# A change to a kernel

A Trainium2 kernel in raw Bass. Each change is traced through the code before it is run; then its result is given, and at the end why.

## The inputs

From the reference program:

~~~python
kernel_name = 'mk_conv_attn_hybrid_d2_conv_nhwc384_0b9d5f'
~~~

The reference program's inputs, by name, type and shape:

~~~text
x: float32 [8, 32, 32, 384]
L0_conv_qkv_w: float32 [384, 1152]
L0_conv_qkv_b: float32 [1152]
L0_conv_proj_w: float32 [384, 384]
L0_conv_proj_b: float32 [384]
L0_conv_rel_pos_h: float32 [63, 64]
L0_conv_rel_pos_w: float32 [63, 64]
L1_attn_Wq: float32 [384, 384]
L1_attn_Wk: float32 [384, 384]
L1_attn_Wv: float32 [384, 384]
L1_attn_Wo: float32 [384, 384]
L1_attn_bo: float32 [384]
L1_ffn_c_fc_1: float32 [1536, 32]
L1_ffn_c_fc_2: float32 [1, 12]
L1_ffn_c_proj_1: float32 [32, 1536]
L1_ffn_c_proj_2: float32 [12, 1]
~~~

## The kernel

This version passes the check below. Parts that the changes do not touch are left out, as marked.

~~~python
from contextlib import ExitStack
import concourse.bass as bass
from concourse import mybir
F32 = mybir.dt.float32
F16 = mybir.dt.float16
BF16 = mybir.dt.bfloat16
ALU = mybir.AluOpType
ACT = mybir.ActivationFunctionType
AX = mybir.AxisListType
P = 128
IMG = 32
T = IMG * IMG
NT = T // P
C = 384
NC_ = C // P
# ... lines 16 to 18 left out
BANK = 512
# ... lines 20 to 22 left out
NF = FF // P
FA, FB = 32, 12
# ... lines 25 to 50 left out
def allocate(nc, ctx, m):
    def sb(name, shape, dt):
        return ctx.enter_context(nc.sbuf_tensor(name, shape, dt))
# ... lines 54 to 64 left out
    m.c1 = sb("c1", [3 * FA, FF], F16)
    m.cp = sb("cp", [P, NF, FA], F32)
    m.cf2 = sb("cf2", [P, FB], F32)
    m.f2sum = sb("f2sum", [P, 1], F32)
    m.cp2 = sb("cp2", [P, FB], F32)
    m.spread = sb("spread", [P, FA], F32)
# ... lines 71 to 77 left out
    m.x = sb("x", [P, NT, C], F32)
    m.hT = sb("hT", [P, NC_, T], F16)
    m.lT = sb("lT", [P, NC_, T], F16)
    m.o = sb("o", [P, NT, C], F32)
    m.qa = sb("qa", [P, NH, T], F16)
    m.qb = sb("qb", [P, NH, T], F16)
    m.qc = sb("qc", [P, NH, T], F16)
    m.ka0 = sb("ka0", [P, NH, T], F16)
    m.kc = sb("kc", [P, NH, T], F16)
    m.v = sb("v", [P, NT, NH, VW], F16)
    m.p32 = sb("p32", [P, RING, 2, BANK], F32)
    m.ph = sb("ph", [P, RING, 2, BANK], F16)
    m.pl = sb("pl", [P, RING, 2, BANK], F16)
    m.stats = sb("stats", [P, NT, 6], F32)
    m.mv = sb("mv", [P, NT, 2], F32)
    m.gstats = sb("gstats", [P, 2, 6], F32)
    m.gmv = sb("gmv", [P, NC_, 2], F32)
    m.small = sb("small", [P, 6, NT], F32)
    m.ln = sb("ln", [P, 3, NT], F32)
    m.rowt = sb("rowt", [NT, P], F16)
# ... lines 98 to 103 stand in the diff
    def __init__(self, nc, ctx, m, d, norm, qkv, stored):
        self.nc, self.m, self.d, self.norm, self.qkv, self.stored = nc, m, d, norm, qkv, stored
        held = m.p32[:, :, :, :].rearrange("p a b c -> p (a b c)")[:, 0:9 * C].rearrange("p (n a b) -> p n a b", n=3, a=3)
        self.stage = [held[:, 0], held[:, 1], held[:, 2], m.x[:, 0:3, :], m.x[:, 3:6, :]]
        self.pieces = []
        w0 = d.qkv_w.rearrange("(k p) n -> p k n", p=P)
        for k in range(NC_):
            self.pieces.append((w0[:, k, :].rearrange("p (a b) -> p a b", a=3), m.wqkv_hi[0][:, k, :].rearrange("p (a b) -> p a b", a=3),
                                m.wqkv_lo[0][:, k, :].rearrange("p (a b) -> p a b", a=3)))
        for i, w in enumerate((d.wq, d.wk, d.wv)):
            self.pieces.append((w.rearrange("(k p) n -> p k n", p=P), m.wqkv_hi[1][:, :, i * C:(i + 1) * C], m.wqkv_lo[1][:, :, i * C:(i + 1) * C]))
        for n, w in enumerate((d.proj_w, d.wo)):
            self.pieces.append((w.rearrange("(k p) n -> p k n", p=P), m.wo_hi[n][:, :, :], m.wo_lo[n][:, :, :]))
        self.rel2 = m.ph[:, 0, :, :].rearrange("p a b -> p (a b)").bitcast(F32)[0:NREL, 0:4 * HD].rearrange("p (a b) -> p a b", a=4)
        self.anti = m.ph[:, 1, :, :].rearrange("p a b -> p (a b)").bitcast(F32)[0:NREL, 0:NREL]
        self.c1in = m.pl[:, 0, :, :].rearrange("p a b -> p (a b)").bitcast(F32)[:, 0:NF * FA].rearrange("p (a b) -> p a b", a=NF)
        self.cpin = m.o[0:FA, 0:4, :].rearrange("p a b -> p (a b)")
        self.relf = m.pl[:, 1, :, :].rearrange("p a b -> p (a b)").bitcast(F32)[:, 0:2 * NREL].rearrange("p (a b) -> p a b", a=2)
        self.loads = [ctx.enter_context(nc.semaphore(f"const_load{i}")) for i in range(self.NS)]
        names = ("ffn_in", "first_in", "rel_in", "biases_in", "hi_done", "lo_done", "ident_made", "group_made", "anti_made", "bv_made", "ka_made", "made",
# ... lines 124 to 139 left out
    def weight_high(self, act, i):
        _, hi, _ = self.pieces[i]
        act.wait_ge(self.loads[i % self.NS], 16 * (i // self.NS + 1))
        self.nc.scalar.activation(hi, self.stage[i % self.NS], ACT.Copy).then_inc(self.s["hi_done"], 1)
    def weight_low(self, dve, i):
        _, hi, lo = self.pieces[i]
        dve.wait_ge(self.s["hi_done"], i + 1)
        self.nc.vector.tensor_tensor(lo, self.stage[i % self.NS], hi, ALU.subtract).then_inc(self.s["lo_done"], 1)
    def scalar(self, act):
        nc, m, d, s, norm, qkv = self.nc, self.m, self.d, self.s, self.norm, self.qkv
# ... lines 150 to 157 left out
        nc.scalar.activation(m.cp[:, :, :], m.ps[:, 7, 0:NF * FA].rearrange("p (a b) -> p a b", a=NF), ACT.Copy).then_inc(s["cp_out"], 1)
# ... lines 159 to 163 left out
        for r in range(2):
            nc.scalar.activation(m.c1[r * FA:(r + 1) * FA, :], m.ps[0:FA, 1:4, :].rearrange("p a b -> p (a b)"), ACT.Copy).then_inc(s["c1_hi"], 1)
        act.wait_ge(s["biases_in"], 16 * 6)
        for i in range(2 * NPAIR):
            for parity in range(2):
                qkv.pair_high(act, i, (parity,))
# ... lines 170 to 176 left out
    def vector(self, dve):
        nc, m, s, norm, qkv = self.nc, self.m, self.s, self.norm, self.qkv
# ... lines 179 to 214 left out
        nc.vector.tensor_tensor(m.c1[2 * FA:3 * FA, :], m.ps[0:FA, 1:4, :].rearrange("p a b -> p (a b)"), m.c1[0:FA, :], ALU.subtract).then_inc(s["c1_lo"], 1)
# ... lines 216 to 230 left out
        nc.vector.reduce_sum(m.f2sum[:, :], m.cf2[:, :], AX.X).then_inc(s["const_dve"], 1)
        for i in range(4, len(self.pieces)):
            self.weight_low(dve, i)
    def gpsimd(self, pool):
        nc, m, s, norm, qkv = self.nc, self.m, self.s, self.norm, self.qkv
# ... lines 236 to 268 left out
        for n in range(0, 2 * NC_, 2):
            norm.low(pool, n)
# ... lines 271 to 276 left out
        for j in range(4):
            carve(m.spread[j * FA:(j + 1) * FA, :], ALU.not_equal, 1.0, 0, [[-1, FA]], 1, "filled" if j < 3 else "made")
        for i in range(NPAIR):
            pool.wait_ge(qkv.s["lo"], qkv.s.at("lo", 2 * i + 2))
# ... lines 281 to 284 left out
    def tensor(self, pe):
        nc, m, s, norm, qkv = self.nc, self.m, self.s, self.norm, self.qkv
# ... lines 287 to 291 left out
        for i in range(NF):
            nc.tensor.transpose(m.ps[:, 7, i * FA:(i + 1) * FA], self.cpin[:, i * P:(i + 1) * P], m.ident[0:FA, 0:FA]).then_inc(s["cp_mm"], 1)
# ... lines 294 to 302 left out
        for i in range(NF):
            nc.tensor.transpose(m.ps[0:FA, 1 + i // 4, (i % 4) * P:(i % 4 + 1) * P], self.c1in[:, i, :], m.ident[:, :]).then_inc(s["c1_mm"], 1)
        pe.wait_ge(s["lo_done"], NC_)
        for i in range(2 * NPAIR):
# ... lines 307 to 312 left out
            qkv.pair_products(pe, i, channel_ready=norm.ready if i == 0 else None)
# ... lines 314 to 328 left out
    def at(self, name, n):
        return self.image * self.each[name] + n
# ... lines 331 to 334 left out
class Norm:
    COUNTS = dict(transposed=6, copied=6, stats=6, agg=3, mean_mm=1, mean_out=1, dev=2, dev2=1, var_mm=1, var_eps=1, rstd=1, shift=1,
                  normed=6, hi=6, lo=6)
# ... lines 338 to 343 left out
        c, hf = n // 2, n % 2
        return self.m.xin[:, 4 * hf:4 * hf + 4, c * P:(c + 1) * P]
    def transposes(self, pe, n, bank):
        c, hf = n // 2, n % 2
        for t in range(4 * hf, 4 * hf + 4):
            mm = self.nc.tensor.transpose(self.m.ps[:, bank, (t % 4) * P:(t % 4 + 1) * P], self.m.xin[:, t, c * P:(c + 1) * P], self.m.ident[:, :])
        return mm
    def copy(self, act, n, bank):
        self.nc.scalar.activation(self.unit(n), tiles(self.m.ps[:, bank, :]), ACT.Copy).then_inc(self.s["copied"], 1)
    def stats(self, dve, n, bank):
        return self.nc.vector.bn_stats(self.m.gstats[:, n % 2, :], self.m.ps[:, bank, :])
# ... lines 355 to 357 left out
    def average(self, pe, bank, value):
        for i in range(NC_):
            near = [k for k in range(NC_) if abs(k - i) <= 1]
            for k in near:
                mm = self.nc.tensor.matmul(self.m.ps[:, bank, i:i + 1], self.m.group[:, k, i * P:(i + 1) * P], value(k),
                                           start=(k == near[0]), stop=(k == near[-1]))
        return mm
    def means(self, pe, bank):
        pe.wait_ge(self.s["agg"], self.s.at("agg", NC_))
        return self.average(pe, bank, lambda k: self.m.gmv[:, k, 0:1])
    def mean_out(self, dve, bank):
        return self.nc.vector.tensor_copy(self.mean_g, self.m.ps[:, bank, 0:NC_])
# ... lines 370 to 376 left out
    def variances(self, pe, bank):
        pe.wait_ge(self.s["dev2"], self.s.at("dev2", 1))
        return self.average(pe, bank, lambda k: self.tvar[:, k:k + 1])
    def eps(self, dve, bank):
        return self.nc.vector.tensor_scalar(self.veps, self.m.ps[:, bank, 0:NC_], 1e-5, None, ALU.add)
# ... lines 382 to 386 left out
    def normalise(self, act, n):
# ... lines 388 to 390 left out
        if n >= 2:
            act.wait_ge(s["lo"], s.at("lo", n - 1))
        self.nc.scalar.activation(tiles(self.held(n)), self.unit(n), ACT.Identity, scale=self.rstd[:, c:c + 1],
                                  bias=self.shift[:, c:c + 1]).then_inc(s["normed"], 1)
    def high(self, act, n):
        c, hf = n // 2, n % 2
        act.wait_ge(self.s["normed"], self.s.at("normed", n + 1))
        self.nc.scalar.activation(self.m.xin_hi(c, 4 * hf, 4 * hf + 4), tiles(self.held(n)), ACT.Copy).then_inc(self.s["hi"], 1)
    def low(self, pool, n):
        c, hf = n // 2, n % 2
        half = slice(4 * hf, 4 * hf + 4)
        pool.wait_ge(self.s["hi"], self.s.at("hi", n + 1))
        self.nc.gpsimd.tensor_tensor(self.m.xin_lo(c, 4 * hf, 4 * hf + 4), tiles(self.held(n)), self.m.xin_hi(c, 4 * hf, 4 * hf + 4),
                                     ALU.subtract).then_inc(self.s["lo"], 1)
class FirstNorm(Norm):
    COUNTS = dict(Norm.COUNTS, lo=3, lo_dve=3)
    def held(self, n):
        return (self.m.hT, self.m.lT)[n % 2][:, n // 2, :].bitcast(F32)
    def low_wait(self, eng, n):
        name = "lo" if n % 2 == 0 else "lo_dve"
# ... lines 411 to 413 left out
        self.nc.vector.tensor_scalar(tiles(self.held(n)), self.unit(n), self.rstd[:, c:c + 1], self.shift[:, c:c + 1],
                                     ALU.mult, ALU.add).then_inc(self.s["normed"], 1)
    def low(self, pool, n):
        self.subtract(pool, self.nc.gpsimd, n, "lo")
    def low_dve(self, dve, n):
        self.subtract(dve, self.nc.vector, n, "lo_dve")
    def subtract(self, eng, engine, n, name):
        c, hf = n // 2, n % 2
        half = slice(4 * hf, 4 * hf + 4)
        eng.wait_ge(self.s["hi"], self.s.at("hi", n + 1))
        engine.tensor_tensor(self.m.xin_lo(c, 4 * hf, 4 * hf + 4), tiles(self.held(n)), self.m.xin_hi(c, 4 * hf, 4 * hf + 4),
                             ALU.subtract).then_inc(self.s[name], 1)
    def ready(self, pe, c):
        for n in (2 * c, 2 * c + 1):
            self.low_wait(pe, n)
class Projections:
    COUNTS = (dict(mm=6, hi=12, lo=12, turned_hi=6, turned_lo=6, rel_mm=4, rel_hi=16, rel_lo=16, v_mm=8, v32=8, v_lo=8), dict(mm=6, hi=12, lo=12, v_mm=8, v32=8, v_lo=8))
    def __init__(self, nc, m, layer, s):
        self.nc, self.m, self.layer, self.s = nc, m, layer, s
# ... lines 433 to 440 stand in the diff
        return self.m.xin_lo(k, t0, t1) if self.layer == 0 else self.m.lT[:, k, t0 * P:t1 * P]
    def out2(self, i):
        return flat(self.m.ps[:, self.bank[i]:self.bank[i] + 2, :])
    def pair_products(self, pe, i, input_ready=None, part=(0, 2 * 3 * NC_), channel_ready=None):
        nc, m, s = self.nc, self.m, self.s
        if self.before[i] and part[0] == 0:
            pe.wait_ge(s["lo"], s.at("lo", self.before[i]))
        steps = [(w, x, k) for k in range(NC_) for w, x in ((self.wh, self.high), (self.wh, self.low), (self.wl, self.high))]
        if input_ready is None:
            order = [(n, j) for n in range(len(steps)) for j in range(2)]
        else:
            order = [(n, j) for j in range(2) for n in range(len(steps))]
        for n, j in order[part[0]:part[1]]:
            w, x, k = steps[n]
            if input_ready is not None and n % 3 == 0:
                input_ready(pe, j, k)
            if channel_ready is not None and n % 3 == 0 and j == 0:
                channel_ready(pe, k)
            mm = nc.tensor.matmul(m.ps[:, self.bank[i] + j, :], w[:, k, self.order[i] * P:(self.order[i] + 1) * P], x(k, 4 * j, 4 * j + 4),
                                  start=(n == 0), stop=(n == len(steps) - 1))
        if part[1] == len(order):
            mm.then_inc(s["mm"], 1)
    def fill(self, pe, begin, end):
        each = 2 * 3 * NC_
        for i in range(begin // each, (end - 1) // each + 1):
            self.pair_products(pe, i, part=(max(begin - i * each, 0), min(end - i * each, each)))
    def pair_high(self, act, i, heads=(0, 1)):
        nc, m, s = self.nc, self.m, self.s
        act.wait_ge(s["mm"], s.at("mm", i + 1))
        f = self.order[i]
        for e in heads:
            h = 2 * (f % NPAIR) + e
            dst = m.qa if f < NPAIR else self.ka
            if self.layer == 0:
                nc.scalar.activation(dst[own(h), slot(h), :], self.out2(i)[own(h), :], ACT.Identity, bias=m.bqk[own(h), f:f + 1]).then_inc(s["hi"], 1)
            else:
                nc.scalar.activation(dst[own(h), slot(h), :], self.out2(i)[own(h), :], ACT.Copy).then_inc(s["hi"], 1)
    def pair_low(self, dve, i, heads=(0, 1)):
        nc, m, s, layer = self.nc, self.m, self.s, self.layer
        f = self.order[i]
        for e in heads:
# ... lines 482 to 484 left out
            if layer == 0:
# ... lines 486 to 489 left out
            if layer == 0:
# ... lines 491 to 496 left out
            elif layer == 1:
                last = nc.vector.tensor_copy(self.ka[other(h), slot(h), :], src[own(h), slot(h), :])
            last.then_inc(s["lo"], 1)
    def turned(self, part, p, parity):
        src, dst = ((self.m.qa, self.m.hT), (self.m.qb, self.m.lT))[part]
# ... lines 502 to 504 left out
    def turn(self, pool, part, p, parity):
        dst, src = self.turned(part, p, parity)
        self.nc.gpsimd.tensor_scalar(dst, src, 1.0, 0.0, ALU.mult, ALU.add).then_inc(self.s[("turned_hi", "turned_lo")[part]], 1)
    def turn_all(self, pool):
        s = self.s
        for p in range(NPAIR):
            pool.wait_ge(s["lo"], s.at("lo", 2 * p + 2))
            for part in range(2):
                for parity in range(2):
                    self.turn(pool, part, p, parity)
# ... lines 515 to 533 left out
                    b = self.rel_base(parity, axis)
                    o = self.rel_out(n)[b:b + IMG, i, :].rearrange("p (s w) -> p s w", s=NPAIR)
                    x = q[rows, parity * NPAIR:(parity + 1) * NPAIR, :] if axis == 0 else turned[rows, :, :]
                    mm = nc.tensor.matmul(o, r[rows, axis, t0:t0 + IMG], x.rearrange("p s (a b) -> p s a b", a=IMG)[:, :, pos, :],
                                          start=(k == 0), stop=(k == 2), skip_group_check=True)
        mm.then_inc(s["rel_mm"], 1)
    def rel_views(self, r, buf):
        n, parity, axis = r // 4, r // 2 % 2, r % 2
        b = self.rel_base(parity, axis)
        src = self.rel_out(n)[b:b + IMG, :, :].rearrange("p i (s w) -> p i s w", s=NPAIR)
        full = buf[b:b + IMG, parity * NPAIR:(parity + 1) * NPAIR, :].rearrange("p s (h w) -> p s h w", h=IMG)
        if axis == 0:
            return src.rearrange("p i s w -> p s i w"), full[:, :, 8 * n:8 * n + 8, :]
        return src.rearrange("p i s h -> p s h i"), full[:, :, :, 8 * n:8 * n + 8]
    def rel_high(self, act, r):
        act.wait_ge(self.s["rel_mm"], self.s.at("rel_mm", r // 4 + 1))
        src, dst = self.rel_views(r, self.m.qa)
        self.nc.scalar.activation(dst, src, ACT.Copy).then_inc(self.s["rel_hi"], 1)
    def rel_low(self, dve, r):
        dve.wait_ge(self.s["rel_hi"], self.s.at("rel_hi", r + 1))
# ... lines 554 to 560 stand in the diff
        if t >= 2:
# ... lines 562 to 569 stand in the diff
    def v_high(self, act, t):
        nc, m, s = self.nc, self.m, self.s
        act.wait_ge(s["v_mm"], s.at("v_mm", t + 1))
        nc.scalar.activation(m.v[:, t, :, 0:HD], m.ps[:, 6 + t % 2, 0:C].rearrange("p (h d) -> p h d", d=HD), ACT.Copy)
        nc.scalar.activation(m.o[:, t, :], m.ps[:, 6 + t % 2, 0:C], ACT.Copy).then_inc(s["v32"], 1)
    def v_low(self, pool, t):
        pool.wait_ge(self.s["v32"], self.s.at("v32", t + 1))
        self.nc.gpsimd.tensor_tensor(self.m.v[:, t, :, HD + 1:VW], self.m.o[:, t, :].rearrange("p (h d) -> p h d", d=HD), self.m.v[:, t, :, 0:HD],
                                     ALU.subtract).then_inc(self.s["v_lo"], 1)
def flat_tile(ap):
    return ap if len(ap.shape) == 2 else ap.rearrange("p t q -> p (t q)")
class Attention:
    COUNTS = (dict(scores=48, exp=48, hi=48, pl_dve=24, pl_pool=48, pv=48, use=116, free=116, combined=6, row=96, recip=12,
                   out=12, ot_hi=6),
              dict(scores=36, exp=36, hi=36, pl_dve=18, pl_pool=36, pv=36, use=84, free=84, combined=6, row=96, recip=12,
                   out=12, ot_hi=6))
    def __init__(self, nc, m, layer, s, proj, norm=None, next_in=None):
        self.nc, self.m, self.layer, self.s, self.proj, self.norm_, self.next_in = nc, m, layer, s, proj, norm, next_in
        self.ka = m.ka0 if layer == 0 else m.qb
        self.causal = layer == 1
# ... lines 590 to 631 left out
        self.index = {}
        for u in self.prologue + [u for st in steps for u in st] + self.tail:
            self.index[u] = len(self.index)
        assert norm is None and not self.causal or self.COUNTS[layer]["use"] == len(self.index) and self.COUNTS[layer]["scores"] == self.N
        ahead = (4, 5, 0, 1, 2, 3) if self.causal else (4, 5, 2, 3)
        self.banks = [ahead[r % len(ahead)] if r < len(self.prologue) else 4 + r % 2 for r in range(len(self.index))]
        self.last_use = [max((q for q in range(r) if self.banks[q] == self.banks[r]), default=None) for r in range(len(self.index))]
        self.scores_after = [max((q for q, bank in enumerate(self.banks) if bank in (2 * i, 2 * i + 1)), default=None) for i in range(2)]
# ... lines 640 to 648 left out
        hf, _, q0 = self.groups[i % self.NG]
# ... lines 650 to 656 left out
    def bank(self, u):
        return self.banks[self.index[u]]
    def use(self, pe, u):
        nc, m, s, r = self.nc, self.m, self.s, self.index[u]
        if self.last_use[r] is not None:
            pe.wait_ge(s["free"], s.at("free", self.last_use[r] + 1))
        bank = self.bank(u)
        if u[0] == "max":
# ... lines 665 to 668 left out
            if diag:
                nc.tensor.matmul(m.ps[:, bank, w - P:w], m.identb[:, :], m.mask_qk[:, :], start=True, stop=False, skip_group_check=True)
            mm = nc.tensor.matmul(m.ps[:, bank, 0:w], m.qa[:, sl, qt * P:(qt + 1) * P], self.ka[:, sl, kh * BANK:kh * BANK + w],
                                  start=not diag, stop=True, skip_group_check=True)
        elif u[0] == "row":
            _, h = u
            pe.wait_ge(s["combined"], s.at("combined", h + 1))
            mm = nc.tensor.matmul(m.ps[0:NT, bank, 0:P], m.mxp[:, h % 2, 0, :], m.minus[:, :], start=True, stop=True, skip_group_check=True)
        elif u[0] == "unit":
            if u[1] == 0:
                pe.wait_ge(self.next_in, 16 * (self.norm_.s.image + 1))
            mm = self.norm_.transposes(pe, u[1], bank)
        elif u[0] == "mean":
            mm = self.norm_.means(pe, bank)
        elif u[0] == "variance":
            mm = self.norm_.variances(pe, bank)
        else:
            _, c, hf = u
            pe.wait_ge(s["out"], s.at("out", 4 * c + 3 + hf))
            for t in range(4 * hf, 4 * hf + 4):
                mm = nc.tensor.transpose(m.ps[:, bank, (t % 4) * P:(t % 4 + 1) * P], m.o[:, t, c * P:(c + 1) * P], m.ident[:, :])
        mm.then_inc(s["use"], 1)
    def score_tiles(self, pe, i):
        nc, m, s = self.nc, self.m, self.s
        h, g = i // self.NG, i % self.NG
        hf, kt0, q0 = self.groups[g]
# ... lines 695 to 703 left out
        for j in range(2):
            nc.tensor.matmul(outs[j], self.ka[:, sl, keys[j]], m.qa[:, sl, q], start=True, stop=False)
            if self.layer == 0:
# ... lines 707 to 715 left out
    def weighted_values(self, pe, i):
        nc, m, s = self.nc, self.m, self.s
        h, g = i // self.NG, i % self.NG
        hf, kt0, q0 = self.groups[g]
        half = 2 * h + hf
# ... lines 721 to 723 left out
        if first and half >= 2:
            pe.wait_ge(s["out"], s.at("out", half - 1))
# ... lines 726 to 728 left out
        for j in range(2):
            kt = kt0 + j
            for qt in range(q0 // P, 4 * (hf + 1)):
                if self.causal and qt < kt:
                    continue
# ... lines 734 to 739 left out
        for n, (c0, w, e, v) in enumerate(work):
            mm = nc.tensor.matmul(m.ps[:, 6 + half % 2, c0:c0 + w], e, v, start=(first and n == 0),
# ... lines 742 to 764 left out
    def high_part(self, act, i):
# ... lines 766 to 769 left out
        self.nc.scalar.activation(m.ph[:, i % RING, :, 0:w], m.p32[:, i % RING, :, 0:w], ACT.Copy).then_inc(self.s["hi"], 1)
    def ot_high(self, act, u):
        _, c, hf = u
        act.wait_ge(self.s["use"], self.s.at("use", self.index[u] + 1))
        self.nc.scalar.activation(self.m.hT[:, c, hf * BANK:(hf + 1) * BANK], self.m.ps[:, self.bank(u), :], ACT.Copy).then_inc(self.s["ot_hi"], 1)
    def scalar(self, act):
        nc, m, s = self.nc, self.m, self.s
        for i in range(self.N):
# ... lines 778 to 783 left out
            for u in self.uses_at[i]:
                if u[0] == "ot":
                    self.ot_high(act, u)
                elif u[0] == "unit":
                    act.wait_ge(s["use"], s.at("use", self.index[u] + 1))
                    self.norm_.copy(act, u[1], self.bank(u))
# ... lines 790 to 792 left out
        if self.norm_at:
            act.wait_ge(self.norm_.s["lo"], self.norm_.s.at("lo", 2 * NC_))
        for u in self.tail:
            self.ot_high(act, u)
    def release(self, dve, u):
        nc, m, s, r = self.nc, self.m, self.s, self.index[u]
        bank = self.bank(u)
        if u[0] == "max":
# ... lines 801 to 803 left out
            nc.vector.reduce_max(m.mxp[:, h % 2, kh, qt:qt + 1], m.ps[:, bank, 0:w], AX.X).then_inc(s["free"], 1)
            if n == self.NTL - 1:
                self.combine(dve, h)
        elif u[0] == "row":
# ... lines 808 to 811 left out
            nc.vector.tensor_copy(m.rowt[:, :], m.ps[0:NT, bank, 0:P]).then_inc(s["free"], 1)
        elif u[0] == "unit":
            n = u[1]
            dve.wait_ge(self.norm_.s["copied"], self.norm_.s.at("copied", n + 1))
            self.norm_.stats(dve, n, bank).then_inc(s["free"], 1)
# ... lines 817 to 819 left out
        elif u[0] == "mean":
            dve.wait_ge(s["use"], s.at("use", r + 1))
            self.norm_.mean_out(dve, bank).then_inc(s["free"], 1)
            dve.wait_ge(s["free"], s.at("free", r + 1))
            self.norm_.deviations(dve)
        elif u[0] == "variance":
            dve.wait_ge(s["use"], s.at("use", r + 1))
            self.norm_.eps(dve, bank).then_inc(s["free"], 1)
            self.norm_.shifts(dve)
        else:
            _, c, hf = u
            dve.wait_ge(s["ot_hi"], s.at("ot_hi", 2 * c + hf + 1))
            half = slice(hf * BANK, (hf + 1) * BANK)
            nc.vector.tensor_tensor(m.lT[:, c, half], m.ps[:, bank, :], m.hT[:, c, half], ALU.subtract).then_inc(s["free"], 1)
    def combine(self, dve, h):
        nc, m, s, both = self.nc, self.m, self.s, self.both
        dve.wait_ge(s["free"], s.at("free", self.index[("max", h, self.NTL - 1)] + 1))
        nc.vector.tensor_tensor(m.mxp[:, h % 2, 0, both], m.mxp[:, h % 2, 0, both], m.mxp[:, h % 2, 1, both], ALU.max).then_inc(s["combined"], 1)
    def low_part(self, eng, engine, i, sem, part):
# ... lines 839 to 842 left out
        engine.tensor_tensor(m.pl[:, i % RING, part, 0:w], m.p32[:, i % RING, part, 0:w], m.ph[:, i % RING, part, 0:w], ALU.subtract).then_inc(sem, 1)
    def normalise(self, dve, i):
        nc, m, s = self.nc, self.m, self.s
        h, g = i // self.NG, i % self.NG
        hf = self.groups[g][0]
        half = 2 * h + hf
        acc = m.ps[:, 6 + half % 2, 0:4 * (HD + 1)].rearrange("p (t c) -> p t c", c=HD + 1)
        dve.wait_ge(s["pv"], s.at("pv", i + 1))
        if half == 0:
            dve.wait_ge(self.proj.s["v_lo"], self.proj.s.at("v_lo", NT))
        nc.vector.reciprocal(m.rs[:, half % 2, :], acc[:, :, HD]).then_inc(s["recip"], 1)
        dve.wait_ge(s["recip"], s.at("recip", half + 1))
        nc.vector.tensor_tensor(m.o[:, hf * 4:(hf + 1) * 4, h * HD:(h + 1) * HD], acc[:, :, 0:HD],
                                m.rs[:, half % 2, :].unsqueeze(2).broadcast_to([P, 4, HD]), ALU.mult).then_inc(s["out"], 1)
# ... lines 857 to 872 left out
    def gpsimd(self, pool, beside):
        nc = self.nc
        for i in range(self.N):
# ... lines 876 to 878 left out
            if ("variance",) in self.uses_at[i]:
                pool.wait_ge(self.s["free"], self.s.at("free", self.index[("variance",)] + 1))
                self.norm_.root(pool)
            if i in self.norm_at:
                self.norm_.low(pool, self.norm_at[i])
    def row_in(self, sp, h):
        m = self.m
        sp.wait_ge(self.s["free"], self.s.at("free", self.index[("row", h)] + 1))
        sp.dma_start(m.qc[mrow(h):mrow(h) + 1, slot(h), :].rearrange("p (a b) -> p a b", a=NT), m.rowt[:, :]).then_inc(self.s["row"], 16)
    def outputs_ready(self, eng, c, hf):
        eng.wait_ge(self.s["free"], self.s.at("free", self.index[("ot", c, hf)] + 1))
class OutProjection:
    BANKS = (0, 1, 2, 3, 6, 7, 0, 1)
    COUNTS = dict(biased=8, mm=8, added=8, stats=8, mv=8, eps=2, rstd=2, shift=2, normed=8)
    def __init__(self, nc, m, layer, s, attn, x_in=None):
        self.nc, self.m, self.layer, self.s, self.attn, self.x_in = nc, m, layer, s, attn, x_in
    def bias(self, pool, t):
        m = self.m
        self.nc.gpsimd.tensor_tensor(m.x[:, t, :], m.x[:, t, :], m.bo[self.layer][:, :].unsqueeze(1).broadcast_to([P, t.stop - t.start, C]),
# ... lines 898 to 903 left out
    def products(self, pe, t, channels):
        nc, m, a = self.nc, self.m, self.attn
        steps = [(x, w, k) for k in channels for x, w in ((m.hT, m.wo_hi[self.layer]), (m.hT, m.wo_lo[self.layer]), (m.lT, m.wo_hi[self.layer]))]
        if channels[0] == 0:
# ... lines 908 to 914 left out
        if channels[-1] == NC_ - 1:
            a.outputs_ready(pe, NC_ - 1, t // 4)
        for n, (x, w, k) in enumerate(steps):
            mm = nc.tensor.matmul(m.ps[:, self.BANKS[t], 0:C], x[:, k, t * P:(t + 1) * P], w[:, k, :],
                                  start=(channels[0] == 0 and n == 0), stop=(channels[-1] == NC_ - 1 and n == len(steps) - 1))
        if channels[-1] == NC_ - 1:
# ... lines 921 to 953 left out
    def norm(self, act, t, dst):
        act.wait_ge(self.s["shift"], self.s.at("shift", t // 4 + 1))
        self.nc.scalar.activation(dst[:, t, :], self.m.x[:, t, :], ACT.Identity, scale=self.m.ln[:, 1, t:t + 1],
                                  bias=self.m.ln[:, 2, t:t + 1]).then_inc(self.s["normed"], 1)
# ... lines 958 to 971 left out
        for hf in range(2):
            self.root(pool, hf)
class LayerNorm:
    BANKS = ((4, 5, 2), (3, 6, 7))
    COUNTS = dict(transposed=6, hi=6, lo=6)
# ... lines 977 to 987 left out
    def high(self, act, hf, c):
        act.wait_ge(self.s["transposed"], self.s.at("transposed", 3 * hf + c + 1))
        self.nc.scalar.activation(self.m.hT[:, c, hf * BANK:(hf + 1) * BANK], self.m.ps[:, self.BANKS[hf][c], :], ACT.Copy).then_inc(self.s["hi"], 1)
# ... lines 991 to 999 left out
    def low(self, dve, hf, c):
        half = slice(hf * BANK, (hf + 1) * BANK)
        dve.wait_ge(self.s["hi"], self.s.at("hi", 3 * hf + c + 1))
        self.nc.vector.tensor_tensor(self.m.lT[:, c, half], self.m.ps[:, self.BANKS[hf][c], :], self.m.hT[:, c, half], ALU.subtract).then_inc(self.s["lo"], 1)
    def vector(self, dve):
        for hf in range(2):
            for c in range(NC_):
                self.low(dve, hf, c)
    def ready(self, pe, j, k):
        pe.wait_ge(self.s["lo"], self.s.at("lo", 3 * j + k + 1))
class FeedForward:
    NHID = RING
    PAIRS = NF // 2
    BANKS = (6, 0)
    COUNTS = dict(scaled=8, summed=8, offset=2, x2=8, x2_t=2, x2_hi=4, x2_lo=2, up=12, act=12, each=6, o2=2, spread=2, widened=4, added=8)
    def __init__(self, nc, m, s, proj):
# ... lines 1016 to 1018 left out
        self.stack = flat(m.ph[0:3 * FA, 1, :, :])
        self.o2 = flat(m.pl[:, 0:2, :, :].rearrange("p r a b -> p r (a b)")).bitcast(F32)
    def scale(self, pool, t):
        pool.wait_ge(self.proj.s["added"], self.proj.s.at("added", t + 1))
        self.nc.gpsimd.tensor_tensor(self.scaled[:, t, :].rearrange("p (a b) -> p a b", b=FB), self.m.x[:, t, :].rearrange("p (a b) -> p a b", b=FB),
                                     self.m.cf2[:, :].unsqueeze(1).broadcast_to([P, FA, FB]), ALU.mult).then_inc(self.s["scaled"], 1)
    def sum(self, dve, t):
        dve.wait_ge(self.s["scaled"], self.s.at("scaled", t + 1))
        self.nc.vector.reduce_sum(self.x2[:, t, :], self.scaled[:, t, :].rearrange("p (a b) -> p a b", b=FB), AX.X).then_inc(self.s["summed"], 1)
    def norm(self, dve, hf):
        nc, m, s = self.nc, self.m, self.s
        half = slice(4 * hf, 4 * hf + 4)
        self.proj.shift(dve, hf)
        dve.wait_ge(self.proj.s["shift"], self.proj.s.at("shift", hf + 1))
        nc.vector.tensor_scalar(m.ln[:, 2, half], m.ln[:, 2, half], m.f2sum[:, 0:1], None, ALU.mult).then_inc(s["offset"], 1)
        dve.wait_ge(s["summed"], s.at("summed", 4 * (hf + 1)))
        dve.wait_ge(s["offset"], s.at("offset", hf + 1))
        for t in range(4 * hf, 4 * hf + 4):
            nc.vector.tensor_scalar(self.x2[:, t, :], self.x2[:, t, :], m.ln[:, 1, t:t + 1], m.ln[:, 2, t:t + 1], ALU.mult, ALU.add).then_inc(s["x2"], 1)
    def input(self, dve):
        for t in range(NT):
            self.proj.add(dve, t)
            if t >= 1:
                self.proj.aggregate(dve, t - 1)
            if t == 4:
                self.proj.eps(dve, 0)
# ... lines 1045 to 1053 stand in the diff
    def x2_transposes(self, pe, hf):
        for t in range(4 * hf, 4 * hf + 4):
            pe.wait_ge(self.s["x2"], self.s.at("x2", t + 1))
            mm = self.nc.tensor.transpose(self.m.ps[0:FA, hf, (t % 4) * P:(t % 4 + 1) * P], self.x2[:, t, :], self.m.ident[:, :])
        mm.then_inc(self.s["x2_t"], 1)
    def x2_high(self, act, hf):
        half = slice(hf * BANK, (hf + 1) * BANK)
        act.wait_ge(self.s["x2_t"], self.s.at("x2_t", hf + 1))
        for r in (0, 2):
# ... lines 1063 to 1081 stand in the diff
            act.wait_ge(self.s["each"], self.s.at("each", (i - self.NHID) // 2 + 1))
        self.nc.scalar.activation(self.m.p32[:, i % self.NHID, :, :], self.m.ps[:, 0:2, :], ACT.Gelu).then_inc(self.s["act"], 1)
    def down(self, pe, n):
        m, s = self.m, self.s
        hf, f = 2 * n // self.PAIRS, 4 * n % NF
        pe.wait_ge(s["act"], s.at("act", 2 * n + 2))
        for q in range(4):
            mm = self.nc.tensor.matmul(m.ps[q * FA:(q + 1) * FA, 6 + hf, :], m.cp[:, f + q, :], m.p32[:, (2 * n + q // 2) % self.NHID, q % 2, :],
                                       start=(f == 0), stop=(f == NF - 4), skip_group_check=True)
        mm.then_inc(s["each"], 1)
    def o2_out(self, dve, hf):
        dve.wait_ge(self.s["each"], self.s.at("each", self.PAIRS // 2 * (hf + 1)))
        self.nc.vector.tensor_copy(self.o2[:, hf * BANK:(hf + 1) * BANK], self.m.ps[:, 6 + hf, :]).then_inc(self.s["o2"], 1)
    def spread(self, pe, hf):
        pe.wait_ge(self.s["o2"], self.s.at("o2", hf + 1))
        if hf == 1:
            pe.wait_ge(self.s["act"], self.s.at("act", 2 * self.PAIRS))
        for t in range(4 * hf, 4 * hf + 4):
            mm = self.nc.tensor.matmul(self.m.ps[:, self.BANKS[hf], t % 4 * FA:(t % 4 + 1) * FA], self.o2[:, t * P:(t + 1) * P], self.m.spread[:, :], start=True, stop=True)
        mm.then_inc(self.s["spread"], 1)
    def widened(self, n):
        buf = self.m.ph if n % 2 == 0 else self.m.pl
        return flat(buf[:, 2:4, :, :].rearrange("p r a b -> p r (a b)")).bitcast(F32)[:, 0:2 * C].rearrange("p (t a b) -> p t a b", t=2, b=FB)
    def widen(self, dve, n):
        hf, t = n // 2, 2 * (n % 2)
# ... lines 1107 to 1109 left out
        y = self.m.ps[:, self.BANKS[hf], t * FA:(t + 2) * FA].rearrange("p (t a) -> p t a", a=FA)
        self.nc.vector.tensor_tensor(self.widened(n), y.unsqueeze(3).broadcast_to([P, 2, FA, FB]),
                                     self.m.cp2[:, :].unsqueeze(1).unsqueeze(1).broadcast_to([P, 2, FA, FB]), ALU.mult).then_inc(self.s["widened"], 1)
    def add(self, pool, n):
        pool.wait_ge(self.s["widened"], self.s.at("widened", n + 1))
        x = self.m.x[:, 2 * n:2 * n + 2, :]
        self.nc.gpsimd.tensor_tensor(x, self.widened(n).rearrange("p t a b -> p t (a b)"), x, ALU.add).then_inc(self.s["added"], 2)
    def store(self, sp, out_ap, stored):
        for hf in range(2):
# ... lines 1119 to 1125 left out
def build(nc, x, qkv_w, qkv_b, proj_w, proj_b, rel_h, rel_w, wq, wk, wv, wo, bo, c_fc_1, c_fc_2, c_proj_1, c_proj_2, out):
# ... lines 1127 to 1133 left out
    with ExitStack() as ctx:
# ... lines 1135 to 1145 left out
        ff_s = Counters(nc, ctx, "ff", **FeedForward.COUNTS)
        work = []
        for b in range(images):
            w = Image()
            w.norm = Norm(nc, m, norm_s.of(b - 1)) if b else FirstNorm(nc, m, first_s)
            w.qkv0 = Projections(nc, m, 0, qkv0_s.of(b))
            if b == 0:
                w.qkv0.bank, w.qkv0.before = (6, 4, 2, 0, 4, 2), (0, 0, 0, 0, 4, 6)
            w.with_v = ((0,), (1,), (2,), (3,), (), (), (), ()) if b else ((), (), (0,), (1,), (2,), (3,), (), ())
            work.append(w)
        for b, w in enumerate(work):
            w.next = work[b + 1] if b + 1 < images else None
            w.attn0 = Attention(nc, m, 0, attn0_s.of(b), w.qkv0, w.next.norm if w.next else None, next_in)
            w.proj0 = OutProjection(nc, m, 0, proj0_s.of(b), w.attn0, x_in)
            w.ln = LayerNorm(nc, m, ln_s.of(b), w.proj0)
            w.qkv1 = Projections(nc, m, 1, qkv1_s.of(b))
            w.attn1 = Attention(nc, m, 1, attn1_s.of(b), w.qkv1)
            w.proj1 = OutProjection(nc, m, 1, proj1_s.of(b), w.attn1)
            w.ff = FeedForward(nc, m, ff_s.of(b), w.proj1)
        prologue = Prologue(nc, ctx, m, d, work[0].norm, work[0].qkv0, stored)
        REL_ORDER = list(range(16))
# ... lines 1167 to 1181 stand in the diff
                    if before and n == 1:
                        pe.wait_ge(before.ff.s["widened"], before.ff.s.at("widened", 4))
                    qkv0.rel_products(pe, n)
                if t == 5 and not before:
                    prologue.ready(pe)
                if t == 5:
                    pe.wait_ge(qkv0.s["rel_lo"], qkv0.s.at("rel_lo", RELS - 2))
                for u in attn0.prologue_part(t):
                    attn0.use(pe, u)
            def beside_row():
                qkv0.v_products(pe, NT - 1)
                pe.wait_ge(qkv0.s["rel_lo"], qkv0.s.at("rel_lo", RELS))
            attn0.tensor(pe, proj0.between(pe), beside_row)
            proj0.rest(pe)
            ln.tensor(pe, 0)
            qkv1.pair_products(pe, 0, ln.ready, (0, EACH // 2))
            ln.tensor(pe, 1)
            qkv1.pair_products(pe, 1, ln.ready, (0, EACH // 2))
            for i in range(2):
                qkv1.pair_products(pe, i, ln.ready, (EACH // 2, EACH))
            for i in range(2, PAIRS):
                qkv1.pair_products(pe, i)
            for t in range(NT):
                qkv1.v_products(pe, t)
                if t == 3:
                    pe.wait_ge(qkv1.s["lo"], qkv1.s.at("lo", 2 * PAIRS))
                for u in attn1.prologue_part(t):
                    attn1.use(pe, u)
            attn1.tensor(pe, proj1.between(pe))
            proj1.rest(pe)
# ... lines 1212 to 1236 stand in the diff
            for t in range(NT):
                qkv0.v_high(act, t)
                for n in w.with_v[t]:
                    for r in range(4 * n, 4 * n + 4):
                        qkv0.rel_high(act, r)
            attn0.scalar(act)
            ln.scalar(act)
            for i in range(PAIRS):
                qkv1.pair_high(act, i)
# ... lines 1246 to 1262 stand in the diff
                qkv0.rel_low(dve, r)
            for u in attn0.prologue:
                attn0.release(dve, u)
            def after_row():
                for r in REL_ORDER[-2:]:
                    qkv0.rel_low(dve, r)
            attn0.vector(dve, after_row)
            proj0.vector(dve)
            ln.vector(dve)
            for i in range(PAIRS):
                qkv1.pair_low(dve, i)
            for u in attn1.prologue:
                attn1.release(dve, u)
            attn1.vector(dve)
            ff.input(dve)
# ... lines 1278 to 1286 stand in the diff
            low(4, (0,))
            ff.widen(dve, 0)
            ff.widen(dve, 1)
            low(4, (1,))
            low(5, (0,))
            ff.o2_out(dve, 1)
            low(5, (1,))
            ff.widen(dve, 2)
            ff.widen(dve, 3)
        def gpsimd(pool, w):
            qkv0, attn0, proj0, qkv1, attn1, proj1, ff = w.qkv0, w.attn0, w.proj0, w.qkv1, w.attn1, w.proj1, w.ff
            for t in range(NT):
                qkv0.v_low(pool, t)
            attn0.gpsimd(pool, proj0.bias_tiles)
            proj0.gpsimd(pool)
            pool.wait_ge(proj0.s["normed"], proj0.s.at("normed", NT))
            proj1.bias(pool, slice(0, NT))
            for t in range(NT):
                qkv1.v_low(pool, t)
            attn1.gpsimd(pool, None)
            for t in range(NT):
                ff.scale(pool, t)
# ... lines 1309 to 1311 left out
            if w.next:
                w.next.qkv0.turn_all(pool)
            for n in range(4):
                ff.add(pool, n)
        def sync(sp, b, w):
# ... lines 1317 to 1319 left out
            if w.next:
                sp.wait_ge(w.qkv0.s["v_mm"], w.qkv0.s.at("v_mm", NT))
# ... lines 1322 to 1326 left out
            w.ff.store(sp, out_tiles[b], stored)
# ... lines 1328 to 1371 left out
~~~

## The check

Each version is built for the chip and then run in the instruction-level simulator with its race detector on. The run must end, and the outputs must be finite and agree with the reference within bounds. A version can fail by a data race, a semaphore race, a deadlock, NaN or inf, wrong values, a read of memory that it has not written, or a refusal by the build. The simulator fills memory that was never written with NaN and refuses most reads of bytes that still belong to an earlier tile.

## Change 1, to the kernel above

~~~diff
--- before.py
+++ after.py
@@ -98,6 +98,7 @@
     m.mxp = sb("mxp", [P, 2, 2, NT], F32)
     m.minus = sb("minus", [P, P], F32)
     m.rs = sb("rs", [P, 2, 4], F32)
+    m.idle = sb("idle", [P, 1], F32)
     m.ps = ctx.enter_context(nc.psum_tensor("ps", [P, 8, BANK], F32))
 class Prologue:
     NS = 5
@@ -433,8 +434,8 @@
         self.wh, self.wl = m.wqkv_hi[layer], m.wqkv_lo[layer]
         self.ka = m.ka0 if layer == 0 else m.qb
         self.order = (0, 1, 2, 3, 4, 5) if layer == 0 else (0, 3, 1, 4, 2, 5)
-        self.bank = (6, 4, 2, 4, 2, 4) if layer == 0 else (0, 2, 4, 6, 0, 2)
-        self.before = (0, 0, 0, 4, 6, 8) if layer == 0 else (0, 0, 0, 0, 2, 4)
+        self.bank = (4, 6, 2, 4, 2, 4) if layer == 0 else (0, 2, 4, 6, 0, 2)
+        self.before = (0, 0, 0, 2, 6, 8) if layer == 0 else (0, 0, 0, 0, 2, 4)
     def high(self, k, t0, t1):
         return self.m.xin_hi(k, t0, t1) if self.layer == 0 else self.m.hT[:, k, t0 * P:t1 * P]
     def low(self, k, t0, t1):
@@ -554,7 +555,7 @@
         src, hi = self.rel_views(r, self.m.qa)
         _, lo = self.rel_views(r, self.m.qb)
         self.nc.vector.tensor_tensor(lo, src, hi, ALU.subtract).then_inc(self.s["rel_lo"], 1)
-    def v_products(self, pe, t):
+    def v_products(self, pe, t, channels=range(NC_)):
         nc, m, s = self.nc, self.m, self.s
         if t == 0 and self.layer == 1:
             pe.wait_ge(s["lo"], s.at("lo", 8))
@@ -562,8 +563,12 @@
             pe.wait_ge(s["v32"], s.at("v32", t - 1))
         steps = [(x, w, k) for k in range(NC_) for x, w in ((self.high, self.wh), (self.high, self.wl), (self.low, self.wh))]
         for n, (x, w, k) in enumerate(steps):
+            if k not in channels:
+                continue
             mm = nc.tensor.matmul(m.ps[:, 6 + t % 2, 0:C], flat_tile(x(k, t, t + 1)), w[:, k, 2 * C:3 * C],
                                   start=(n == 0), stop=(self.layer == 1 and n == len(steps) - 1))
+        if channels[-1] < NC_ - 1:
+            return
         if self.layer == 0:
             mm = nc.tensor.matmul(m.ps[:, 6 + t % 2, 0:C], m.ones16[:, :], m.bv16[:, :], start=False, stop=True)
         mm.then_inc(s["v_mm"], 1)
@@ -1045,9 +1050,10 @@
             self.proj.statistics(dve, t)
             if t >= 2:
                 self.sum(dve, t - 2)
+            if t == 6:
+                self.norm(dve, 0)
         self.proj.aggregate(dve, NT - 1)
         self.proj.eps(dve, 1)
-        self.norm(dve, 0)
         self.sum(dve, NT - 2)
         self.sum(dve, NT - 1)
         self.norm(dve, 1)
@@ -1063,19 +1069,22 @@
             self.nc.scalar.activation(self.stack[r * FA:(r + 1) * FA, half], self.m.ps[0:FA, hf, :], ACT.Copy).then_inc(self.s["x2_hi"], 1)
     def x2_low(self, dve, hf):
         half = slice(hf * BANK, (hf + 1) * BANK)
-        dve.wait_ge(self.s["x2_hi"], self.s.at("x2_hi", 2 * (hf + 1)))
+        dve.wait_ge(self.s["x2_hi"], self.s.at("x2_hi", 2 * hf + 1))
         self.nc.vector.tensor_tensor(self.stack[FA:2 * FA, half], self.m.ps[0:FA, hf, :], self.stack[0:FA, half], ALU.subtract).then_inc(self.s["x2_lo"], 1)
     def up(self, pe, i):
         m, s = self.m, self.s
         hf, f = i // self.PAIRS, 2 * (i % self.PAIRS)
         if i == 0:
             pe.wait_ge(s["x2_lo"], s.at("x2_lo", 2))
+            pe.wait_ge(s["x2_hi"], s.at("x2_hi", 4))
         else:
             pe.wait_ge(s["act"], s.at("act", i))
         for j in range(2):
             mm = self.nc.tensor.matmul(m.ps[:, j, :], m.c1[:, (f + j) * P:(f + j + 1) * P], self.stack[:, hf * BANK:(hf + 1) * BANK],
                                        start=True, stop=True)
         mm.then_inc(s["up"], 1)
+    def table(self, act):
+        self.nc.scalar.activation(self.m.idle[:, :], self.m.f2sum[:, :], ACT.Gelu)
     def gelu(self, act, i):
         act.wait_ge(self.s["up"], self.s.at("up", i + 1))
         if i >= self.NHID and i % 2 == 0:
@@ -1167,15 +1176,15 @@
         RELS = 16
         PAIRS = 2 * NPAIR
         EACH = 6 * NC_
-        FILL = (0, 6, 6, 6, 6, 6, 6, 6, 6, 6, 0, 0)
-        HIGHS = (0, 1, 4, 5, 7, 8, 10, 11)
+        FILL = (0, 5, 5, 5, 5, 5, 5, 5, 5, 5, 5, 4)
+        HIGHS = (1, 2, 4, 5, 8, 9, 11, 11)
         SPREADS = (7, 8, 9, 10)
+        SECOND = 10
         def tensor(pe, w, before):
             qkv0, attn0, proj0, ln, qkv1, attn1, proj1, ff = w.qkv0, w.attn0, w.proj0, w.ln, w.qkv1, w.attn1, w.proj1, w.ff
             for t in range(NT - 1):
-                if before and t == 0:
-                    pe.wait_ge(before.ff.s["widened"], before.ff.s.at("widened", 2))
-                qkv0.v_products(pe, t)
+                if not before or t > 0:
+                    qkv0.v_products(pe, t)
                 for n in w.with_v[t]:
                     if n == 0:
                         pe.wait_ge(qkv0.s["lo"], qkv0.s.at("lo", 2 * PAIRS))
@@ -1212,25 +1221,32 @@
             if w.next:
                 norm, after = w.next.norm, w.next.qkv0
                 pe.wait_ge(norm.s["lo"], norm.s.at("lo", 2 * NC_))
+                after.pair_products(pe, 0)
                 pe.wait_ge(proj1.s["added"], proj1.s.at("added", 6))
-                after.pair_products(pe, 0)
                 after.pair_products(pe, 1)
             pe.wait_ge(proj1.s["added"], proj1.s.at("added", NT))
             ff.x2_transposes(pe, 0)
+            if w.next:
+                after.pair_products(pe, 2, part=(0, SECOND))
             ff.x2_transposes(pe, 1)
             if w.next:
-                after.pair_products(pe, 2)
-            for i in range(2 * ff.PAIRS + 1):
-                if i < 2 * ff.PAIRS:
-                    ff.up(pe, i)
-                if i == 1 and w.next:
-                    pe.wait_ge(after.s["lo"], after.s.at("lo", 2))
-                if i < 2 * ff.PAIRS and FILL[i] and w.next:
+                after.pair_products(pe, 2, part=(SECOND, EACH))
+            for i in range(2 * ff.PAIRS):
+                ff.up(pe, i)
+                if FILL[i] and w.next:
                     after.fill(pe, 3 * EACH + sum(FILL[:i]), 3 * EACH + sum(FILL[:i + 1]))
-                if i >= 2 and i % 2 == 0:
+                if i >= 3 and i % 2 == 1:
+                    if i == 3 and w.next:
+                        pe.wait_ge(after.s["lo"], after.s.at("lo", 4))
                     ff.down(pe, i // 2 - 1)
-                if i == 8:
+                if i == 9:
                     ff.spread(pe, 0)
+            if w.next:
+                pe.wait_ge(ff.s["widened"], ff.s.at("widened", 2))
+                after.v_products(pe, 0, range(NC_ - 1))
+            ff.down(pe, ff.PAIRS - 1)
+            if w.next:
+                after.v_products(pe, 0, range(NC_ - 1, NC_))
             ff.spread(pe, 1)
         def scalar(act, w):
             qkv0, attn0, ln, qkv1, attn1, ff = w.qkv0, w.attn0, w.ln, w.qkv1, w.attn1, w.ff
@@ -1246,17 +1262,18 @@
             for t in range(NT):
                 qkv1.v_high(act, t)
             attn1.scalar(act)
+            ff.table(act)
             if w.next:
                 w.next.qkv0.pair_high(act, 0)
             ff.x2_high(act, 0)
-            ff.x2_high(act, 1)
             if w.next:
                 w.next.qkv0.pair_high(act, 1)
+            ff.x2_high(act, 1)
             for i in range(2 * ff.PAIRS):
                 ff.gelu(act, i)
-                if i in HIGHS and w.next:
-                    n = HIGHS.index(i)
-                    w.next.qkv0.pair_high(act, 2 + n // 2, (n % 2,))
+                for n in range(len(HIGHS)):
+                    if HIGHS[n] == i and w.next:
+                        w.next.qkv0.pair_high(act, 2 + n // 2, (n % 2,))
         def vector(dve, w):
             qkv0, attn0, proj0, ln, qkv1, attn1, ff = w.qkv0, w.attn0, w.proj0, w.ln, w.qkv1, w.attn1, w.ff
             for r in REL_ORDER[:-2]:
@@ -1278,9 +1295,9 @@
             def low(i, heads=(0, 1)):
                 if w.next:
                     w.next.qkv0.pair_low(dve, i, heads)
-            low(0)
             ff.x2_low(dve, 0)
             ff.x2_low(dve, 1)
+            low(0)
             for i in range(1, 4):
                 low(i)
             ff.o2_out(dve, 0)
~~~

### Trace

1. The hunks.
- New SBUF tensor `m.idle` [P, 1] F32.
- Layer 0 `bank` becomes (4, 6, 2, 4, 2, 4), `before` (0, 0, 0, 2, 6, 8).
- `v_products` takes `channels`; it returns early without the bias matmul and the `v_mm` increment.
- `ff.input`: `norm(dve, 0)` moves into the loop at t == 6.
- `x2_low` waits `x2_hi` >= 2·hf+1 instead of 2·(hf+1); `up(0)` also waits `x2_hi` >= 4; new `table`.
- `FILL`, `HIGHS`, `SECOND`; `v_products(pe, 0)` of later images moves into the previous image's tail.
- PE tail: pair 0 before `added` 6, pair 2 split around `x2_transposes(pe, 1)`, `down` at odd i, `spread(pe, 0)` at i == 9.
- ACT: `table`, then pair_high 0, x2_high 0, pair_high 1, x2_high 1.
- DVE: `low(0)` moves after both `x2_low`.

2. `x2_low` against `x2_high`. `x2_high` loops `for r in (0, 2)`. Each trip is `activation(self.stack[r * FA:(r + 1) * FA, half], self.m.ps[0:FA, hf, :], ACT.Copy).then_inc(self.s["x2_hi"], 1)`. For hf = 0 the r = 0 copy raises `x2_hi` to 1 and the r = 2 copy raises it to 2. For hf = 1 the values are 3 and 4.
The old waits were 2 and 4, after both copies. The new waits are 1 and 3, after the first copy only.
SBUF side: `x2_low` reads `stack[0:32]`, written by r = 0, which the wait covers. It writes `stack[32:64]`, while r = 2 writes `stack[64:96]`; these are disjoint.
PSUM side: `x2_low` reads `self.m.ps[0:FA, hf, :]`, and the r = 2 copy reads the same `ps[0:32, hf, :]`: bank hf, quadrant 0. Does anything order these two reads? The r = 2 copy has no wait of its own. It follows r = 0 on the ACT queue, so it runs just when `x2_hi` reaches 1, which is the moment DVE is released. The move of `low(0)` behind `x2_low` leaves DVE idle at that wait, so the overlap is the likely schedule.
The Trainium skill, "PSUM — Partial Sum Buffer", states that a ScalarE read and a VectorE read of one bank × quadrant at the same time raise `PSUM_COLLISION`, reads against reads included. The new `up(0)` wait on `x2_hi` >= 4 holds PE only and does nothing for DVE. This is an unordered pair of two engines on bank 0 quadrant 0, and again on bank 1. It does not depend on `w.next`, so it occurs in image 0.

3. Pair 0 on banks 4 and 5, before `added` 6. `OutProjection.BANKS = (0, 1, 2, 3, 6, 7, 0, 1)` excludes 4 and 5. The last attention users there are the `ot` uses. `products` waits `a.outputs_ready(pe, NC_ - 1, t // 4)`, that is on `free` at the `ot` index, and `release` increments `free` after DVE's read, which follows `ot_hi`. The list `self.tail` is built in lines left out; on the printed lines, `proj1.rest` has passed that wait before pair 0.
Pair 1 on banks 6 and 7 (tiles 4 and 5) follows `added` >= 6. Pair 2 on banks 2 and 3 follows `added` >= 8. Both are covered by those waits.

4. Bank reuse by `before`. `lo` counts 2 per pair. Pair 3 uses bank 4 after pair 0 and waits `lo` >= 2. Pair 4 uses bank 2 after pair 2 and waits 6. Pair 5 uses bank 4 after pair 3 and waits 8. Each number matches its predecessor. Image 0 overrides both tuples.
`down(0)` writes bank 6, held by pair 1; the wait `lo` >= 4 at i == 3 stands in front of it.

5. `FILL` sums to 10·5 + 4 = 54 = 3·18. Cumulative: i=1: 0–5, 5–10, 10–15, i=4: 15–20, 20–25, 25–30, 30–35, i=8: 35–40, 40–45, 45–50, i=11: 50–54. Pair 3 ends and pair 4 starts at i=4; pair 4 ends and pair 5 starts at i=8; pair 5 ends at i=11.
`HIGHS`: pair 2 after gelu 1 and 2, pair 3 after gelu 4 and 5, pair 4 after gelu 8 and 9, pair 5 twice after gelu 11. Each `mm` of pairs 3 to 5 comes from the fill of the same i or earlier, which needs only `up(i)` and the `lo` waits; pair 2's comes before the loop.

6. Deadlock trace.
- i=1: `lo` 2 needs `low(0)`, behind both `x2_low`. Those need x2_high 1, which follows pair_high 1 and `x2_t` 2, all issued earlier on PE.
- i=4: `lo` 6 needs `low(2)`, hence the highs after gelu 1 and 2, which are past.
- i=8: `lo` 8 needs `low(3)`, hence the highs after gelu 4 and 5.
- `o2_out(0)` waits `each` 3, from `down(2)` at i=7; `spread(0)` at i=9 follows it.
- `low(4, (0,))` needs the high after gelu 8; the wait before `widen` lies in lines left out, and `spread(0)` at i=9 is the producer of its bank. `widened` 2 is awaited only after the loop.
No cycle appears.

7. The p32 ring with `down` delayed. `down(n)` is now issued at i = 2n+3, for n = 0..4, and `down(5)` after the loop: six in all, as `each=6`. The value of RING is left out; `ph[:, 2:4]` needs at least 4 slots. With 4, gelu 4 waits `each` 1, from `down(0)` at i=3, and gelu 10 waits `each` 4, from `down(3)` at i=9. Gelu 5 overwrites slot 1 after that same wait. The ring holds.

8. The moved `v_products(pe, 0)`. It writes bank 6 columns 0:384. Bank 6 held `down` hf 0, then `spread(0)` (`BANKS = (6, 0)`), read by `widen` 0 and 1; the wait `widened` >= 2 moved with the call. Channels 0–1 give n = 0..5 with `start` at n = 0 and return, since `channels[-1]` = 1 < 2. `down(5)` has hf = 1, f = 8 and writes bank 7 with no `start`. Channel 2 gives n = 6..8, the bias and one `v_mm`, so the count stays 8.
`v_products(pe, 1)` on bank 7 follows `spread(1)`, which waits `o2` 2. The removed block carried only the `widened` wait.

9. `norm(dve, 0)` at t == 6. It waits `summed` >= 4; sums 0..3 are issued at t = 2..5. `eps(dve, 0)` at t == 4 precedes it. The wait inside `proj.shift` and the pool order of `root` against `scale` are left out. Later statistics write `stats` and `mv`, not `ln[:, :, 0:4]` on any printed line.

10. `table` reads `m.f2sum`, written in the prologue by `reduce_sum(...).then_inc(s["const_dve"], 1)`, long before DVE increments that ACT awaits in attention. It writes only `m.idle`, which nothing reads. Successive images write `idle` from ACT, with awaited ACT increments such as `act` in between. Both operands are fp32 SBUF and legal.

11. Weighing. Steps 3 to 8 and 10 close; step 9 rests partly on omitted lines and shows no fault. Step 2 leaves the ACT r = 2 read and the DVE read of `ps[0:32, hf, :]` unordered on every schedule, first met in the feed-forward of image 0. The expected result is a PSUM bank conflict reported as a data race; a pass would need the detector to let two reads of one bank go by.

Verdict before the run: it fails with a data race (chance of passing: 30 in 100).

### Result

The version failed with a data race.

~~~text
PsumBankConflict: PSUM bank conflict (core 0): DVE READ(ps) and the earlier Activation READ(ps) both use PSUM bank 0, partitions 0-31, and nothing orders them: the earlier instruction is Activation instruction #324 and engine DVE is only synchronized with Activation instructions through #323.
Prior Instruction I-35039 : ACT Activation out=[dt.float16@ph_set+263168:[[4096, 32], [1, 512]]] in=[dt.float32@ps_set:[[4096, 32], [1, 512]], 0, 1, 0] func=ActivationFunctionType.Copy  update:S[ff_x2_hi]++1
Current Instruction I-41438 : DVE TensorTensor wait:S[ff_x2_hi]>=1 out=[dt.float16@ph_set+132096:[[4096, 32], [1, 512]]] in=[dt.float32@ps_set:[[4096, 32], [1, 512]], dt.float16@ph_set+1024:[[4096, 32], [1, 512]]] op=AluOpType.subtract  update:S[ff_x2_lo]++1
~~~

## Trying a fix

Step 2 of the trace found this: Activation #324, the r = 2 copy of `x2_high(act, 0)`, is beyond the #323 that `ff_x2_hi` >= 1 covers for DVE. The repair must order both ACT copies before `x2_low`, for each hf; only that wait needs restoring.

~~~diff
--- before.py
+++ after.py
@@ -1070,5 +1070,5 @@
     def x2_low(self, dve, hf):
         half = slice(hf * BANK, (hf + 1) * BANK)
-        dve.wait_ge(self.s["x2_hi"], self.s.at("x2_hi", 2 * hf + 1))
+        dve.wait_ge(self.s["x2_hi"], self.s.at("x2_hi", 2 * (hf + 1)))
         self.nc.vector.tensor_tensor(self.stack[FA:2 * FA, half], self.m.ps[0:FA, hf, :], self.stack[0:FA, half], ALU.subtract).then_inc(self.s["x2_lo"], 1)
     def up(self, pe, i):
~~~

The waits become 2 and 4, so DVE reads banks 0 and 1 only after both ACT copies. Both increments come from adjacent ACT instructions that need nothing from `x2_low`, so no cycle arises, and `up(0)` keeps a redundant wait. The remaining risk is a fault hidden later: the delayed `down`, the moved `v_products`, or an order resting on left-out lines. The trace found none there, so a pass is likely. Chance of passing: 88 in 100.

The patched version passed the check.

The pass confirms that a wait for both copies orders the `x2_low` reads; the patched version was not run on a chip. The patch cures the fault. An order of both copies before `x2_low` is not the only repair: by the printed lines, which were not run that way, a wait for `x2_lo` in front of each r = 2 copy would also order the two reads. The patch gives up the overlap of the r = 2 copy with the subtract, which the lowered wait had sought, and leaves the `x2_hi` >= 4 wait in `up(0)` redundant. The rest of the change stays, though no run tested any of its hunks alone.

## Why change 1 failed

The deciding rule is in the Trainium skill, "PSUM — Partial Sum Buffer": two different engines that access one bank × quadrant at the same time collide, reads against reads included. Before the change, the wait for `2 * (hf + 1)` covered both ScalarE copies of each half.

A chip would be harmed: where the reads overlap, that page reports `PSUM_COLLISION`, status 1004, and mostly wrong data for the readers (not run on hardware).

The trace in hindsight. Step 2 decided it, and it holds. The message settles the doubt in step 11: the detector reports a read against a read. Bank 1 (hf = 1) is not named, since the run stopped at bank 0; the restored wait covers it too. Steps 3, 6 and 9 rested on left-out lines (`self.tail`, the wait before `widen`, the wait inside `proj.shift`), and step 7 assumed RING = 4, which the message bears out: the partition step of `ph` is 4096 elements, and 4096 / (2 · 512) = 4. The patched version keeps all of that code and passes, so those places raise nothing in the simulator.

To carry over. When a semaphore wait is lowered on a producer that increments once per instruction, list the producer's instructions now left after the wait and check whether any still touches a PSUM bank × quadrant that the released engine reads or writes, with nothing else to order the two; a read against a read counts.
